# Residual add of the attention layer moved from the Vector engine to a DRAM copy of x plus an accumulating DMA, with PSUM evacuation on the Scalar engine

A Trainium2 kernel in raw Bass, reviewed for correctness before it was run.

## The reference

~~~python
import numpy as np
import jax
import jax.numpy as jnp
def _softmax(x, axis=-1):
    return jax.nn.softmax(x, axis=axis)
def _gelu(x):
    return jax.nn.gelu(x, approximate=True)
def _silu(x):
    return jax.nn.silu(x)
def _sigmoid(x):
    return jax.nn.sigmoid(x)
def _layernorm(x, axis=-1, eps=1e-5):
    m = jnp.mean(x, axis=axis, keepdims=True)
    v = jnp.var(x, axis=axis, keepdims=True)
    return (x - m) / jnp.sqrt(v + eps)
def _scatter_add(tgt, idx, src, axis=0):
    return tgt.at[idx].add(src)
def _segment_sum(src, seg, n):
    return jax.ops.segment_sum(src, seg, n)
kernel_name = 'mk_adj_preln_d1_adj_256_5315cd'
def setup_inputs(seed: int = 0):
    np.random.seed(seed)
    _w = jnp.asarray
    def _rec_inputs():
        import jax
        import jax.numpy as jnp
        _gk = jax.random.key(seed)
        x = -0.0005207 + 1.001 * jax.random.normal(jax.random.fold_in(_gk, 1), (8192, 256), jnp.float32)
        _a = jax.random.bernoulli(jax.random.fold_in(_gk, 2), 0.00390625, (8192, 8192))
        adj = _a.astype(jnp.int32)
        return x, adj
    x, adj = _rec_inputs()
    def _L0_gnn_setup():
        import jax, jax.numpy as jnp
        import numpy as np
        N, F_IN, F_OUT = (8192, 256, 256)
        ALPHA = 0.2
        NEG = -9000000000000000.0
        key = jax.random.key(seed)
        k1, k2, k3, k4, k5 = jax.random.split(key, 5)
        h = jax.random.normal(k1, (N, F_IN), dtype=jnp.float32)
        adj = jax.random.randint(k2, (N, N), 0, 2, dtype=jnp.int32)
        W_w = jax.random.normal(k3, (F_IN, F_OUT), dtype=jnp.float32) / np.sqrt(F_IN)
        W_b = jax.random.normal(k4, (F_OUT,), dtype=jnp.float32) * 0.01
        a = jax.random.normal(k5, (2 * F_OUT, 1), dtype=jnp.float32) / np.sqrt(2 * F_OUT)
        return {'h': h, 'adj': adj, 'W_w': W_w, 'W_b': W_b, 'a': a}
    _L0_gnn_all = _L0_gnn_setup()
    _L0_gnn_in = {k: v for k, v in _L0_gnn_all.items() if k in ('W_w', 'W_b', 'a', )}
    del _L0_gnn_all
    return {
        "x": x,
        "adj": adj,
        "L0_gnn_W_w": _L0_gnn_in["W_w"],
        "L0_gnn_W_b": _L0_gnn_in["W_b"],
        "L0_gnn_a": _L0_gnn_in["a"],
    }
def reference(x, adj, L0_gnn_W_w, L0_gnn_W_b, L0_gnn_a):
    import jax
    import jax.numpy as jnp
    def _L0_gnn_ref(h, adj, W_w, W_b, a):
        import jax, jax.numpy as jnp
        import numpy as np
        N, F_IN, F_OUT = (8192, 256, 256)
        ALPHA = 0.2
        NEG = -9000000000000000.0
        Wh = h @ W_w + W_b
        a1 = a[:F_OUT, 0]
        a2 = a[F_OUT:, 0]
        e = jax.nn.leaky_relu((Wh @ a1)[:, None] + (Wh @ a2)[None, :], negative_slope=ALPHA)
        attention = jnp.where(adj > 0, e, NEG)
        attention = jax.nn.softmax(attention, axis=1)
        h_prime = attention @ Wh
        return h_prime
    h = jnp.maximum(_layernorm(x, axis=-1), 0.0)
    x = x + _L0_gnn_ref(h, adj, L0_gnn_W_w, L0_gnn_W_b, L0_gnn_a)
    return x
_drawn_inputs = setup_inputs
def setup_inputs(seed=0):
    import zlib
    import numpy as np
    out = dict(_drawn_inputs(seed))
    spreads = {}
    factors = {'L0_gnn_W_b': 6.633}
    for name, (base, spread) in spreads.items():
        noise = np.random.default_rng([zlib.crc32(name.encode()), seed]).standard_normal(out[name].shape)
        drawn = base * np.exp(spread * noise) if base else spread * noise
        out[name] = jnp.asarray(drawn.astype(out[name].dtype))
    for name, factor in factors.items():
        out[name] = (out[name] * factor).astype(out[name].dtype)
    return out
~~~

## The kernel before

This version passed the check below.

~~~python
import concourse.bass as bass
from concourse import mybir
from contextlib import ExitStack
F32 = mybir.dt.float32
F16 = mybir.dt.float16
BF16 = mybir.dt.bfloat16
I32 = mybir.dt.int32
U8 = mybir.dt.uint8
ALU = mybir.AluOpType
ACT = mybir.ActivationFunctionType
AX = mybir.AxisListType
RMAX = bass.bass_isa.ReduceOp.max
RADD = bass.bass_isa.ReduceOp.add
P = 128
QP = 32
NQ = P // QP
SLOPE = 0.2
EPS = 1e-5
EXPONENT = 0x7F800000
HEADROOM = 2.0 ** 11
TOP_WEIGHT = 2.0 ** -2
SCALE = 2.0 ** 14
TINY = 2.0 ** -100
def gat_layer(nc, x, adj, W_w, W_b, a, out):
    N, F = x.shape
    F1 = F + 1
    F2 = F + 2
    NB = N // P
    R = 1024
    NS = N // R
    M = R // P
    H = M // 2
    NC = 4
    Y = NB // NC
    CW = Y // 4
    NI = Y // 2
    NK = NB // 2
    SETS = 8
    SQ = R // QP // SETS
    NSET = NC * SETS
    R8 = 12
    RING = 4
    KF = F // P
    XG = Y
    AHEAD = 2
    x_cols = x.rearrange("(a k w c e) f -> a k c w (e f)", a=NQ, k=NC, w=CW, c=QP)
    x_rows = x.rearrange("(s h m p) f -> s h p m f", h=2, m=H, p=P)
    out_rows = out.rearrange("(s h m p) f -> s h p m f", h=2, m=H, p=P)
    adj_v = adj.rearrange("(s n q r) (a k j) -> s n k a r q j", n=SETS, q=SQ, r=QP, a=NQ, k=NC)
    q_dram = nc.dram_tensor("q_rows", [NS, R], F32)
    q_store = q_dram.ap().rearrange("s r -> (s r)").rearrange("(a z c e) -> a c z e", a=NQ, z=NC * CW, c=QP)
    ctx = ExitStack()
    with ctx:
        def sb(name, shape, dt):
            return ctx.enter_context(nc.sbuf_tensor(name, shape, dt))
        def sem(name):
            return ctx.enter_context(nc.semaphore(name))
        X = sb("X", [P, NB + AHEAD, F2], F32)
        X16 = X[:, :, :].bitcast(F16).rearrange("p b (k f) -> p b k f", k=2)
        wh_s_t = X[:, AHEAD:AHEAD + NB, :]
        wh = X[:, AHEAD:AHEAD + NB, 0:F]
        wh_one = X[:, AHEAD:AHEAD + NB, 0:F1]
        s_in = X[:, AHEAD:AHEAD + NB, F]
        t_in = X[:, AHEAD:AHEAD + NB, F1]
        rows8 = sb("adj_rows8", [P, R8, SQ, 4 * QP * CW], U8)
        cols8 = sb("adj_cols8", [P, 2, CW, R, 4], U8)
        xr = sb("xr", [P, 2, H, F], F32)
        tiny = sb("tiny", [P, P], BF16)
        mean = sb("mean_wh", [P, F2], F16)
        r_j = sb("r_j", [P, NB], F32)
        c_j = sb("c_j", [P, NB], F32)
        sigma = sb("sigma", [P, 1], F32)
        rden = sb("rden", [P, M], F32)
        EB = 2 * RING
        work = sb("work", [P, 2 * RING * R + EB * R + R], F32)
        Wt = work[:, 0:2 * RING * R].rearrange("p (u e i) -> p u e i", u=RING, e=2)
        Et = work[:, 2 * RING * R:(2 * RING + EB) * R].bitcast(F16).rearrange("p (b k i) -> p b k i", b=EB, k=2)
        q_odd = sb("q_odd", [P, R], F32)
        q_bc = [work[:, (2 * RING + EB) * R:], q_odd[:, :]]
        x_in = work[:, 0:NB * F].rearrange("p (b f) -> p b f", b=NB)
        h = xr[:, 0, 0:2, :]
        hT = xr[:, 0, 2:4, :]
        prod = h[:, 0, :]
        a_row = hT
        Wx = q_odd[:, 0:KF * F2].rearrange("p (k f) -> p k f", k=KF)
        bias = q_odd[:, KF * F2:(KF + 1) * F2]
        ident = q_odd[:, (KF + 1) * F2:(KF + 1) * F2 + P]
        wh_sum = xr[:, 1, 0:2, :]
        small = xr[:, 1, 2:4, :].rearrange("p k f -> p (k f)")
        st = small[:, 0:96].rearrange("p (n v) -> p n v", n=XG)
        mv = small[:, 96:128].rearrange("p (n v) -> p n v", n=XG)
        rstd = small[:, 128:192]
        shift = small[:, 192:256]
        ones = small[:, 256:384]
        mean_hi = small[:, 384:512].bitcast(F16)
        t_j = sb("t_j", [P, NB], F32)
        z_j = sb("z_j", [P, NB], F32)
        q_j = sb("q_j", [P, NB], F32)
        ext = sb("ext", [P, 2], F32)
        top = sb("top", [P, 2], F32)
        sc = sb("sc", [P, 16], F32)
        acc = ctx.enter_context(nc.psum_tensor("acc", [P, M, 512], F32))
        ps_hT = [acc[:, 0, :], acc[:, 1, :]]
        ps_wh = [acc[:, 2, :], acc[:, 3, :]]
        ps_tot = acc[:, 4, :]
        s_par = sem("params_loaded")
        s_x = [sem(f"x_loaded{k}") for k in range(NB // XG)]
        s_rows = [sem(f"adj_loaded{k}") for k in range(R8)]
        s_qst = sem("q_stored")
        s_q = sem("q_loaded")
        s_xr = [sem(f"x_rows_loaded{k}") for k in range(2)]
        s_out = [sem(f"out_stored{k}") for k in range(2)]
        s_ident = sem("ident_step")
        s_wsq = sem("w_squares_in_partition")
        s_wsq_all = sem("w_squares_summed")
        s_wnorm = sem("w_norm_ready")
        s_var = sem("variance_ready")
        s_std = sem("std_ready")
        s_norm = sem("norm_factors_ready")
        s_ext = sem("extremes_ready")
        s_top = sem("extremes_of_all_ready")
        s_zt = sem("exponents_ready")
        s_exp = sem("exps_ready")
        s_qn = sem("q_ready")
        s_c = sem("column_factors_ready")
        s_tot = sem("sum_wh_in_psum")
        s_mean = sem("mean_wh_ready")
        s_chain = sem("vector_chain")
        s_bn = sem("bn_step")
        s_h = sem("h_ready")
        s_ht = sem("h_transposed")
        s_hT = sem("hT_ready")
        s_whp = sem("wh_in_psum")
        s_wh = sem("wh_ready")
        s_sum = sem("wh_summed")
        s_xhi = sem("x_hi_ready")
        s_X = sem("X_ready")
        s_T = sem("adj_transposed")
        s_W = sem("products_ready")
        s_M = sem("weights_ready")
        s_H = sem("weights_hi_ready")
        s_E = sem("weights_split")
        s_pe = sem("units_multiplied")
        s_fin = sem("acc_complete")
        s_rden = sem("rden_ready")
        s_ev = sem("acc_read")
        NPE = NK - 3
        block = ctx.enter_context(nc.Block())
        @block.sync
        def _(sp):
            for k in range(KF):
                sp.dma_start(Wx[:, k, 0:F], W_w[k * P:(k + 1) * P, :]).then_inc(s_par, 16)
            sp.dma_start(bias[:, 0:F], W_b.rearrange("(o f) -> o f", o=1).broadcast_to([P, F])).then_inc(s_par, 16)
            for k in range(2):
                sp.dma_start(a_row[:, k, :], a[k * F:(k + 1) * F, :].rearrange("f o -> o f").broadcast_to([P, F])).then_inc(s_par, 16)
            for k in range(NC):
                xk = x_in[:, k * Y:(k + 1) * Y, :].rearrange("p (w e) f -> p w (e f)", e=4)
                for q in range(NQ):
                    sp.dma_start(xk[QP * q:QP * (q + 1)], x_cols[q, k]).then_inc(s_x[k], 16)
            def load_q(s):
                sp.dma_start(q_bc[s % 2], q_dram.ap()[s:s + 1, :].broadcast_to([P, R])).then_inc(s_q, 16)
            def load_xr(s, half):
                sp.dma_start(xr[:, half], x_rows[s, half]).then_inc(s_xr[half], 16)
            def store(s, half):
                sp.dma_start(out_rows[s, half], xr[:, half]).then_inc(s_out[half], 16)
            sp.wait_ge(s_qn, 1)
            for q in range(NQ):
                sp.dma_start(q_store[q], q_j[QP * q:QP * (q + 1), :].rearrange("p (z e) -> p z e", e=4)).then_inc(s_qst, 16)
            sp.wait_ge(s_qst, 16 * NQ)
            load_q(0)
            sp.wait_ge(s_mean, 1)
            for s in range(NS):
                if s + 1 < NS:
                    sp.wait_ge(s_W, NK * s + 1)
                    load_q(s + 1)
                if s:
                    for half in range(2):
                        sp.wait_ge(s_ev, M * s - H * (1 - half))
                        store(s - 1, half)
                for half in range(2):
                    if s:
                        sp.wait_ge(s_out[half], 16 * s)
                    load_xr(s, half)
            for half in range(2):
                sp.wait_ge(s_ev, M * NS - H * (1 - half))
                store(NS - 1, half)
            for half in range(2):
                sp.wait_ge(s_out[half], 16 * NS)
        @block.gpsimd
        def _(pool):
            nc.gpsimd.memset(ident[:, :], 0.0).then_inc(s_ident, 1)
            pool.wait_ge(s_ident, 1)
            nc.gpsimd.affine_select(out=ident[:, :], in_=ident[:, :], compare_op=ALU.not_equal, fill=1.0, base=0,
                                    pattern=[[-1, P]], channel_multiplier=1).then_inc(s_ident, 1)
            pool.wait_ge(s_wsq, 1)
            nc.gpsimd.partition_all_reduce(sc[:, 1:2], sc[:, 0:1], P, RADD).then_inc(s_wsq_all, 1)
            def add_wh(b, k, first):
                pool.wait_ge(s_wh, b + 1)
                if first:
                    nc.gpsimd.tensor_copy(wh_sum[:, k, :], wh[:, b, :]).then_inc(s_sum, 1)
                else:
                    pool.wait_ge(s_sum, b - 1)
                    nc.gpsimd.tensor_tensor(wh_sum[:, k, :], wh_sum[:, k, :], wh[:, b, :], ALU.add).then_inc(s_sum, 1)
            def load_adj(n):
                if n >= R8:
                    pool.wait_ge(s_T, n - R8 + 1)
                s, k, m = n // NSET, n % NSET // SETS, n % SETS
                for q in range(NQ):
                    pool.dma_start(rows8[QP * q:QP * (q + 1), n % R8], adj_v[s, m, k, q]).then_inc(s_rows[n % R8], 16)
            for b in range(NB):
                add_wh(b, b % 2, b < 2)
                if b >= SETS and b % 4 == 0 and b // 4 - 2 < SETS:
                    load_adj(b // 4 - 2)
            pool.wait_ge(s_ext, 1)
            nc.gpsimd.partition_all_reduce(top[:, :], ext[:, :], P, RMAX).then_inc(s_top, 1)
            for n in range(SETS, NSET * NS):
                load_adj(n)
        @block.scalar
        def _(act):
            act.wait_ge(s_par, 16 * (KF + 3))
            nc.scalar.activation(h, Wx[:, :, 0:F], ACT.Square, accum_out=sc[:, 0:1]).then_inc(s_wsq, 1)
            act.wait_ge(s_wsq_all, 1)
            nc.scalar.activation(sc[:, 2:3], sc[:, 1:2], ACT.Sqrt, scale=float(F)).then_inc(s_wnorm, 1)
            def std(k):
                act.wait_ge(s_var, k + 1)
                v = rstd[:, k * XG:(k + 1) * XG]
                nc.scalar.activation(v, v, ACT.Sqrt).then_inc(s_std, 1)
            std(0)
            act.wait_ge(s_norm, 1)
            def normalise(b, k, first):
                if not first:
                    act.wait_ge(s_ht, b - 1)
                nc.scalar.activation(h[:, k, :], x_in[:, b, :], ACT.Relu, scale=rstd[:, bass.ds(b, 1)],
                                     bias=shift[:, bass.ds(b, 1)]).then_inc(s_h, 1)
            def copy_hT(b, k, first):
                act.wait_ge(s_ht, b + 1)
                if not first:
                    act.wait_ge(s_whp, b - 1)
                nc.scalar.copy(hT[:, k, :], ps_hT[k][:, 0:F]).then_inc(s_hT, 1)
            normalise(0, 0, True)
            normalise(1, 1, True)
            copy_hT(0, 0, True)
            normalise(2, 0, False)
            copy_hT(1, 1, True)
            def pairs(lo, hi):
                with act.Fori(lo, hi) as pair:
                    for k in range(2):
                        normalise(2 * pair + k + 1, (k + 1) % 2, False)
                        copy_hT(2 * pair + k, k, False)
            at_pair = 1
            for k in range(1, NB // XG):
                turn = k * XG // 2
                pairs(at_pair, turn - 2)
                std(k)
                pairs(turn - 2, turn - 1)
                act.wait_ge(s_norm, k + 1)
                at_pair = turn - 1
            pairs(at_pair, NB // 2 - 1)
            normalise(NB - 1, 1, False)
            copy_hT(NB - 2, 0, False)
            copy_hT(NB - 1, 1, False)
            def product(g, i):
                s, k = g // NC, NI * (g % NC) + i
                if k == 0:
                    act.wait_ge(s_q, 16 * s + 16)
                before = NK * s + k - RING
                if before >= 0:
                    act.wait_ge(s_E, before + 1)
                for e in range(2):
                    ins = nc.scalar.mul(Wt[:, i % RING, e, :], q_bc[s % 2], r_j[:, 2 * k + e:2 * k + e + 1])
                ins.then_inc(s_W, 1)
            def high(g, i):
                s, k = g // NC, NI * (g % NC) + i
                act.wait_ge(s_M, NK * s + k + 1)
                before = NK * s + k - RING
                if before >= 0:
                    row, u = before // NK, before % NK
                    if u >= NK - 2:
                        act.wait_ge(s_fin, M * row + M)
                    else:
                        act.wait_ge(s_pe, NPE * row + max(u, 1))
                at = 2 * (i % RING)
                nc.scalar.mul(Et[:, at:at + 2, 0, :], Wt[:, i % RING], SCALE).then_inc(s_H, 1)
            def x_high(k):
                for b in (2 * k, 2 * k + 1):
                    if b >= AHEAD:
                        act.wait_ge(s_X, b - AHEAD + 1)
                    nc.scalar.mul(X16[:, b, 0, 0:F1], wh_one[:, b, :], c_j[:, b:b + 1]).then_inc(s_xhi, 1)
            act.wait_ge(s_zt, 1)
            nc.scalar.activation(q_j[:, :], z_j[:, :], ACT.Exp, scale=1.0 - SLOPE)
            nc.scalar.activation(r_j[:, :], t_j[:, :], ACT.Exp, scale=1.0 - SLOPE)
            nc.scalar.activation(c_j[:, :], t_j[:, :], ACT.Exp, scale=SLOPE)
            nc.scalar.activation(sc[:, 6:7], sc[:, 5:6], ACT.Exp, scale=SLOPE)
            nc.scalar.activation(sc[:, 9:10], sc[:, 5:6], ACT.Exp, scale=1.0 - SLOPE).then_inc(s_exp, 1)
            act.wait_ge(s_exp, 1)
            act.wait_ge(s_c, 1)
            x_high(0)
            def between_rows(g):
                product(g, 5)
                high(g, 2)
            act.wait_ge(s_sum, NB)
            for i in range(RING):
                product(0, i)
            high(0, 0)
            for g in range(NC * NS):
                for i in range(NI):
                    later, at = divmod(NI * g + i + RING, NI)
                    if g and g % NC == 0 and i == 1:
                        between_rows(g)
                    if g and g % NC == 0 and i in (1, 2):
                        if i == 2:
                            high(g, 3)
                            product(g, 6)
                        continue
                    after, turn = divmod(NI * g + i + 1, NI)
                    if after < NC:
                        x_high(NI * after + turn)
                    if after < NC * NS:
                        high(after, turn)
                    if later < NC * NS:
                        product(later, at)
        @block.vector
        def _(dve):
            steps = [0]
            def step(ins):
                steps[0] += 1
                ins.then_inc(s_chain, 1)
                dve.wait_ge(s_chain, steps[0])
            dve.wait_ge(s_par, 16 * (KF + 3))
            dve.wait_ge(s_wsq, 1)
            for k in range(KF):
                for n in range(2):
                    step(nc.vector.tensor_tensor_reduce(out=prod, in0=Wx[:, k, 0:F], in1=a_row[:, n, :],
                                                        scale=1.0, scalar=0.0, op0=ALU.mult, op1=ALU.add,
                                                        accum_out=Wx[:, k, F + n:F + n + 1]))
            for n in range(2):
                step(nc.vector.tensor_tensor_reduce(out=prod, in0=bias[:, 0:F], in1=a_row[:, n, :],
                                                    scale=1.0, scalar=0.0, op0=ALU.mult, op1=ALU.add,
                                                    accum_out=bias[:, F + n:F + n + 1]))
            step(nc.vector.memset(ones, 1.0))
            step(nc.vector.memset(tiny[:, :], TINY))
            step(nc.vector.memset(mean[:, :], 0.0))
            step(nc.vector.tensor_reduce(sc[:, 3:4], bias[:, 0:F], AX.X, ALU.max, apply_absolute_value=True))
            def stats(b, n):
                nc.vector.bn_stats(st[:, n, :], x_in[:, b, :]).then_inc(s_bn, 1)
            def norm(k):
                cols = slice(k * XG, (k + 1) * XG)
                dve.wait_ge(s_bn, (k + 1) * XG)
                for n in range(XG):
                    ins = nc.vector.bn_aggr(mv[:, n, :], st[:, n, :])
                step(ins)
                nc.vector.tensor_scalar(rstd[:, cols], mv[:, :, 1], EPS, None, ALU.add).then_inc(s_var, 1)
                dve.wait_ge(s_std, k + 1)
                step(nc.vector.reciprocal(rstd[:, cols], rstd[:, cols]))
                ins = nc.vector.scalar_tensor_tensor(out=shift[:, cols], in0=mv[:, :, 0], scalar=-1.0, in1=rstd[:, cols],
                                                     op0=ALU.mult, op1=ALU.mult)
                ins.then_inc(s_norm, 1)
                dve.wait_ge(s_norm, k + 1)
            def add_bias(b, k):
                dve.wait_ge(s_whp, b + 1)
                nc.vector.tensor_tensor(wh_s_t[:, b, :], ps_wh[k][:, 0:F2], bias[:, :], ALU.add).then_inc(s_wh, 1)
            dve.wait_ge(s_x[0], 16 * NQ)
            for n in range(XG):
                stats(n, n)
            norm(0)
            for k in range(NB // XG):
                first, half, last = k * XG // 2, (2 * k + 1) * XG // 4, (k + 1) * XG // 2
                more = k + 1 < NB // XG
                if more:
                    dve.wait_ge(s_x[k + 1], 16 * NQ)
                for pair in range(first, half):
                    for n in range(2):
                        add_bias(2 * pair + n, n)
                    if more:
                        for n in range(4 * (pair - first), 4 * (pair - first) + 4):
                            stats((k + 1) * XG + n, n)
                if more:
                    norm(k + 1)
                with dve.Fori(half, last) as pair:
                    for n in range(2):
                        add_bias(2 * pair + n, n)
            dve.wait_ge(s_wh, NB)
            def transpose(g, m):
                n = SETS * g + m
                dve.wait_ge(s_rows[n % R8], 16 * NQ * (n // R8 + 1))
                if g > 1:
                    dve.wait_ge(s_M, NI * (g - 1))
                rows = cols8[:, g % 2, :, m * SQ * QP:(m + 1) * SQ * QP, :].rearrange("p w i e -> p w (i e)").bitcast(I32)
                nc.vector.transpose(rows.rearrange("p w (q r) -> p q w r", q=SQ),
                                    rows8[:, n % R8].bitcast(I32).rearrange("p q (w c) -> p q w c", w=CW)).then_inc(s_T, 1)
            step(nc.vector.tensor_copy(t_j[:, :], t_in))
            nc.vector.tensor_reduce(ext[:, 0:1], t_j[:, :], AX.X, ALU.max)
            step(nc.vector.tensor_reduce(sc[:, 4:5], t_j[:, :], AX.X, ALU.min))
            nc.vector.tensor_scalar(ext[:, 1:2], sc[:, 4:5], -1.0, None, ALU.mult).then_inc(s_ext, 1)
            for m in range(4):
                transpose(0, m)
            dve.wait_ge(s_top, 1)
            step(nc.vector.tensor_scalar(sc[:, 10:11], top[:, 0:1], -1.0, None, ALU.mult))
            step(nc.vector.tensor_scalar(z_j[:, :], s_in, sc[:, 10:11], top[:, 1:2], ALU.max, ALU.min))
            step(nc.vector.tensor_scalar(z_j[:, :], z_j[:, :], top[:, 1:2], None, ALU.subtract))
            step(nc.vector.tensor_scalar(t_j[:, :], t_j[:, :], top[:, 1:2], None, ALU.add))
            nc.vector.tensor_scalar(sc[:, 5:6], top[:, 0:1], top[:, 1:2], None, ALU.add).then_inc(s_zt, 1)
            step(nc.vector.memset(s_in, 1.0))
            dve.wait_ge(s_wnorm, 1)
            step(nc.vector.tensor_scalar(sc[:, 3:4], sc[:, 3:4], sc[:, 2:3], 1.0, ALU.add, ALU.max))
            dve.wait_ge(s_exp, 1)
            def inverse_power(o, v, top_value):
                step(nc.vector.tensor_scalar(o.bitcast(I32), v.bitcast(I32), EXPONENT, EXPONENT, ALU.bitwise_and, ALU.bitwise_xor))
                step(nc.vector.tensor_scalar(o, o, top_value, None, ALU.mult))
            inverse_power(sigma[:, :], sc[:, 9:10], TOP_WEIGHT)
            nc.vector.tensor_scalar(q_j[:, :], q_j[:, :], sigma[:, :], None, ALU.mult).then_inc(s_qn, 1)
            step(nc.vector.tensor_scalar(sc[:, 7:8], sc[:, 6:7], sc[:, 3:4], None, ALU.mult))
            inverse_power(sc[:, 8:9], sc[:, 7:8], HEADROOM)
            nc.vector.tensor_scalar(c_j[:, :], c_j[:, :], sc[:, 8:9], 2.0, ALU.mult, ALU.mult).then_inc(s_c, 1)
            dve.wait_ge(s_c, 1)
            for m in range(4, SETS):
                transpose(0, m)
            dve.wait_ge(s_tot, 1)
            step(nc.vector.tensor_scalar(sc[:, 11:12], sc[:, 8:9], 1.0 / N, None, ALU.mult))
            step(nc.vector.tensor_scalar(mean_hi, ps_tot[:, 0:F], sc[:, 11:12], None, ALU.mult))
            nc.vector.tensor_copy(mean[0:1, 0:F], mean_hi[0:1, :])
            nc.vector.tensor_copy(mean[0:1, F:F1], sc[0:1, 8:9])
            nc.vector.scalar_tensor_tensor(out=mean[QP:QP + 1, 0:F], in0=ps_tot[QP:QP + 1, 0:F], scalar=sc[QP:QP + 1, 11:12],
                                           in1=mean_hi[QP:QP + 1, :], op0=ALU.mult, op1=ALU.subtract).then_inc(s_mean, 1)
            dve.wait_ge(s_sum, NB)
            def weights(g, i):
                dve.wait_ge(s_W, NI * g + i + 1)
                dve.wait_ge(s_T, SETS * (g + 1))
                edges = cols8[:, g % 2, i // 2, :, 2 * (i % 2):2 * (i % 2) + 2].rearrange("p i e -> p e i")
                slot = Wt[:, i % RING]
                nc.vector.scalar_tensor_tensor(out=slot, in0=slot, scalar=sigma[:, 0:1], in1=edges,
                                               op0=ALU.max, op1=ALU.min).then_inc(s_M, 1)
            def low(g, i):
                dve.wait_ge(s_H, NI * g + i + 1)
                at = 2 * (i % RING)
                nc.vector.scalar_tensor_tensor(out=Et[:, at:at + 2, 1, :], in0=Wt[:, i % RING], scalar=SCALE,
                                               in1=Et[:, at:at + 2, 0, :], op0=ALU.mult, op1=ALU.subtract).then_inc(s_E, 1)
            def x_low(k):
                for b in (2 * k, 2 * k + 1):
                    dve.wait_ge(s_xhi, b + 1)
                    nc.vector.scalar_tensor_tensor(out=X16[:, b, 1, 0:F1], in0=wh_one[:, b, :], scalar=c_j[:, b:b + 1],
                                                   in1=X16[:, b, 0, 0:F1], op0=ALU.mult, op1=ALU.subtract).then_inc(s_X, 1)
            def finish(s, half):
                lo = H * half
                dve.wait_ge(s_fin, M * s + (lo + H))
                dve.wait_ge(s_xr[half], 16 * s + 16)
                nc.vector.reciprocal(rden[:, lo:lo + H], acc[:, lo:lo + H, F]).then_inc(s_rden, 1)
                dve.wait_ge(s_rden, 2 * s + (half + 1))
                for m in range(lo, lo + H):
                    nc.vector.scalar_tensor_tensor(out=xr[:, half, m - lo, :], in0=acc[:, m, 0:F], scalar=rden[:, m:m + 1],
                                                   in1=xr[:, half, m - lo, :], op0=ALU.mult, op1=ALU.add).then_inc(s_ev, 1)
            def unit_low(g, i):
                if g < NC:
                    x_low(NI * g + i)
                low(g, i)
            def turn(g, m):
                if g + 1 < NC * NS:
                    transpose(g + 1, m)
            def chunk(g):
                for i in range(NI - 1):
                    weights(g, i + 1)
                    unit_low(g, i)
                    turn(g, i)
                turn(g, NI - 1)
                if g + 1 < NC * NS:
                    weights(g + 1, 0)
                unit_low(g, NI - 1)
            def chunk_after_last(g):
                weights(g, 1)
                low(g, 0)
                turn(g, 0)
                weights(g, 2)
                low(g, 1)
                weights(g, 3)
                turn(g, 1)
                finish(g // NC - 1, 0)
                weights(g, 4)
                finish(g // NC - 1, 1)
                weights(g, 5)
                low(g, 2)
                turn(g, 2)
                low(g, 3)
                weights(g, 6)
                turn(g, 3)
                low(g, 4)
                turn(g, 4)
                weights(g, 7)
                low(g, 5)
                turn(g, 5)
                low(g, 6)
                turn(g, 6)
                turn(g, 7)
                weights(g + 1, 0)
                low(g, 7)
            weights(0, 0)
            for g in range(NC * NS):
                if g and g % NC == 0:
                    chunk_after_last(g)
                else:
                    chunk(g)
            for half in range(2):
                finish(NS - 1, half)
        @block.tensor
        def _(pe):
            pe.wait_ge(s_ident, 2)
            def transpose_h(b, k, first):
                pe.wait_ge(s_h, b + 1)
                if not first:
                    pe.wait_ge(s_hT, b - 1)
                for c in range(KF):
                    ins = nc.tensor.transpose(ps_hT[k][:, c * P:(c + 1) * P], h[:, k, c * P:(c + 1) * P], ident)
                ins.then_inc(s_ht, 1)
            def project(b, k, first):
                pe.wait_ge(s_hT, b + 1)
                if not first:
                    pe.wait_ge(s_wh, b - 1)
                for c in range(KF):
                    ins = nc.tensor.matmul(ps_wh[k][:, 0:F2], hT[:, k, c * P:(c + 1) * P], Wx[:, c, :],
                                           start=(c == 0), stop=(c == KF - 1))
                ins.then_inc(s_whp, 1)
            transpose_h(0, 0, True)
            transpose_h(1, 1, True)
            project(0, 0, True)
            transpose_h(2, 0, False)
            project(1, 1, True)
            with pe.Fori(1, NB // 2 - 1) as pair:
                for k in range(2):
                    transpose_h(2 * pair + k + 1, (k + 1) % 2, False)
                    project(2 * pair + k, k, False)
            transpose_h(NB - 1, 1, False)
            project(NB - 2, 0, False)
            project(NB - 1, 1, False)
            pe.wait_ge(s_sum, NB)
            for k in range(2):
                ins = nc.tensor.matmul(ps_tot[:, 0:F], ones, wh_sum[:, k, :], start=(k == 0), stop=(k == 1))
            ins.then_inc(s_tot, 1)
            pe.wait_ge(s_mean, 1)
            def part(m, k, e, n, last=False):
                return nc.tensor.matmul(acc[:, m, 0:F1], Et[:, 2 * (k % RING) + e, 1 if n == 2 else 0, m * P:(m + 1) * P],
                                        X16[:, 2 * k + e, 1 if n == 1 else 0, 0:F1], start=False, stop=last)
            def first_units(s, first):
                pe.wait_ge(s_E, NK * s + 2)
                if first:
                    pe.wait_ge(s_X, 4)
                for m in range(M):
                    if not first:
                        pe.wait_ge(s_ev, M * s + (m + 1 - M))
                    nc.tensor.matmul(acc[:, m, 0:F1], tiny[:, :], mean[:, 0:F1], start=True, stop=False)
                    for k in range(2):
                        for e in range(2):
                            for n in range(3):
                                ins = part(m, k, e, n)
                ins.then_inc(s_pe, 1)
            def unit(s, k, first):
                pe.wait_ge(s_E, NK * s + (k + 1))
                if first:
                    pe.wait_ge(s_X, 2 * k + 2)
                for e in range(2):
                    for m in range(M):
                        for n in range(3):
                            ins = part(m, k, e, n)
                ins.then_inc(s_pe, 1)
            def last_units(s, first):
                pe.wait_ge(s_E, NK * s + NK)
                if first:
                    pe.wait_ge(s_X, NB)
                for m in range(M):
                    for k in range(NK - 2, NK):
                        for e in range(2):
                            for n in range(3):
                                ins = part(m, k, e, n, k == NK - 1 and e == 1 and n == 2)
                    ins.then_inc(s_fin, 1)
            def super_row(s, first):
                first_units(s, first)
                for k in range(2, NK - 2):
                    unit(s, k, first)
                last_units(s, first)
            super_row(0, True)
            with pe.Fori(1, NS) as s:
                super_row(s, False)
_INS = ["x", "adj", "L0_gnn_W_w", "L0_gnn_W_b", "L0_gnn_a"]
def kernel(**inputs):
    import numpy as np
    import concourse.bacc as bacc
    from concourse.bass_utils import run_bass_kernel_spmd
    nc = bacc.Bacc("TRN2", target_bir_lowering=False, num_devices=1)
    arrays, args = {}, []
    for name in _INS:
        arr = np.ascontiguousarray(inputs[name])
        arrays[f"in_{name}"] = arr
        args.append(nc.dram_tensor(f"in_{name}", arr.shape, mybir.dt.from_np(arr.dtype), kind="ExternalInput").ap())
    out = nc.dram_tensor("out", arrays["in_x"].shape, F32, kind="ExternalOutput").ap()
    gat_layer(nc, *args, out)
    r = run_bass_kernel_spmd(nc, [arrays], core_ids=[0])
    return r.results[0]["out"]
~~~

## The change

The change takes the final scale-and-add off the Vector engine. The sync queue copies `x` into `out` DRAM to DRAM, the Vector engine computes only the reciprocals of the denominators, and the Scalar engine scales each PSUM bank into `xr`. The GpSimd queue then adds `xr` onto `out` with an accumulating DMA. The residual no longer has to be loaded into SBUF, and the Vector engine loses eight wide PSUM passes per super-row.

~~~diff
--- before.py
+++ after.py
@@ -107,10 +107,10 @@
         s_x = [sem(f"x_loaded{k}") for k in range(NB // XG)]
         s_rows = [sem(f"adj_loaded{k}") for k in range(R8)]
         s_qst = sem("q_stored")
         s_q = sem("q_loaded")
-        s_xr = [sem(f"x_rows_loaded{k}") for k in range(2)]
-        s_out = [sem(f"out_stored{k}") for k in range(2)]
+        s_copy = sem("x_copied_to_out")
+        s_out = [sem(f"out_added{k}") for k in range(2)]
         s_ident = sem("ident_step")
         s_wsq = sem("w_squares_in_partition")
         s_wsq_all = sem("w_squares_summed")
         s_wnorm = sem("w_norm_ready")
@@ -158,12 +158,10 @@
                 for q in range(NQ):
                     sp.dma_start(xk[QP * q:QP * (q + 1)], x_cols[q, k]).then_inc(s_x[k], 16)
             def load_q(s):
                 sp.dma_start(q_bc[s % 2], q_dram.ap()[s:s + 1, :].broadcast_to([P, R])).then_inc(s_q, 16)
-            def load_xr(s, half):
-                sp.dma_start(xr[:, half], x_rows[s, half]).then_inc(s_xr[half], 16)
-            def store(s, half):
-                sp.dma_start(out_rows[s, half], xr[:, half]).then_inc(s_out[half], 16)
+            def copy_x(s, half):
+                sp.dma_start(out_rows[s, half], x_rows[s, half]).then_inc(s_copy, 16)
             sp.wait_ge(s_qn, 1)
             for q in range(NQ):
                 sp.dma_start(q_store[q], q_j[QP * q:QP * (q + 1), :].rearrange("p (z e) -> p z e", e=4)).then_inc(s_qst, 16)
             sp.wait_ge(s_qst, 16 * NQ)
@@ -172,21 +170,11 @@
             for s in range(NS):
                 if s + 1 < NS:
                     sp.wait_ge(s_W, NK * s + 1)
                     load_q(s + 1)
-                if s:
-                    for half in range(2):
-                        sp.wait_ge(s_ev, M * s - H * (1 - half))
-                        store(s - 1, half)
                 for half in range(2):
-                    if s:
-                        sp.wait_ge(s_out[half], 16 * s)
-                    load_xr(s, half)
-            for half in range(2):
-                sp.wait_ge(s_ev, M * NS - H * (1 - half))
-                store(NS - 1, half)
-            for half in range(2):
-                sp.wait_ge(s_out[half], 16 * NS)
+                    copy_x(s, half)
+            sp.wait_ge(s_copy, 16 * 2 * NS)
         @block.gpsimd
         def _(pool):
             nc.gpsimd.memset(ident[:, :], 0.0).then_inc(s_ident, 1)
             pool.wait_ge(s_ident, 1)
@@ -212,10 +200,21 @@
                 if b >= SETS and b % 4 == 0 and b // 4 - 2 < SETS:
                     load_adj(b // 4 - 2)
             pool.wait_ge(s_ext, 1)
             nc.gpsimd.partition_all_reduce(top[:, :], ext[:, :], P, RMAX).then_inc(s_top, 1)
+            def add_out(s, half):
+                pool.wait_ge(s_copy, 16 * 2 * (s + 1))
+                pool.wait_ge(s_ev, M * s + H * (half + 1))
+                pool.dma_start(out_rows[s, half], xr[:, half], accum_op=ALU.add).then_inc(s_out[half], 16)
             for n in range(SETS, NSET * NS):
                 load_adj(n)
+                if n > NSET and n % NSET == 2 * SETS + 6:
+                    for half in range(2):
+                        add_out(n // NSET - 1, half)
+            for half in range(2):
+                add_out(NS - 1, half)
+            for half in range(2):
+                pool.wait_ge(s_out[half], 16 * NS)
         @block.scalar
         def _(act):
             act.wait_ge(s_par, 16 * (KF + 3))
             nc.scalar.activation(h, Wx[:, :, 0:F], ACT.Square, accum_out=sc[:, 0:1]).then_inc(s_wsq, 1)
@@ -280,8 +279,14 @@
                     else:
                         act.wait_ge(s_pe, NPE * row + max(u, 1))
                 at = 2 * (i % RING)
                 nc.scalar.mul(Et[:, at:at + 2, 0, :], Wt[:, i % RING], SCALE).then_inc(s_H, 1)
+            def scale(s, half):
+                if s:
+                    act.wait_ge(s_out[half], 16 * s)
+                act.wait_ge(s_rden, 2 * s + (half + 1))
+                for m in range(H * half, H * half + H):
+                    nc.scalar.mul(xr[:, half, m - H * half, :], acc[:, m, 0:F], rden[:, m:m + 1]).then_inc(s_ev, 1)
             def x_high(k):
                 for b in (2 * k, 2 * k + 1):
                     if b >= AHEAD:
                         act.wait_ge(s_X, b - AHEAD + 1)
@@ -296,8 +301,10 @@
             act.wait_ge(s_c, 1)
             x_high(0)
             def between_rows(g):
                 product(g, 5)
+                for half in range(2):
+                    scale(g // NC - 1, half)
                 high(g, 2)
             act.wait_ge(s_sum, NB)
             for i in range(RING):
                 product(0, i)
@@ -318,8 +325,10 @@
                     if after < NC * NS:
                         high(after, turn)
                     if later < NC * NS:
                         product(later, at)
+            for half in range(2):
+                scale(NS - 1, half)
         @block.vector
         def _(dve):
             steps = [0]
             def step(ins):
@@ -439,17 +448,12 @@
                 for b in (2 * k, 2 * k + 1):
                     dve.wait_ge(s_xhi, b + 1)
                     nc.vector.scalar_tensor_tensor(out=X16[:, b, 1, 0:F1], in0=wh_one[:, b, :], scalar=c_j[:, b:b + 1],
                                                    in1=X16[:, b, 0, 0:F1], op0=ALU.mult, op1=ALU.subtract).then_inc(s_X, 1)
-            def finish(s, half):
+            def reciprocals(s, half):
                 lo = H * half
                 dve.wait_ge(s_fin, M * s + (lo + H))
-                dve.wait_ge(s_xr[half], 16 * s + 16)
                 nc.vector.reciprocal(rden[:, lo:lo + H], acc[:, lo:lo + H, F]).then_inc(s_rden, 1)
-                dve.wait_ge(s_rden, 2 * s + (half + 1))
-                for m in range(lo, lo + H):
-                    nc.vector.scalar_tensor_tensor(out=xr[:, half, m - lo, :], in0=acc[:, m, 0:F], scalar=rden[:, m:m + 1],
-                                                   in1=xr[:, half, m - lo, :], op0=ALU.mult, op1=ALU.add).then_inc(s_ev, 1)
             def unit_low(g, i):
                 if g < NC:
                     x_low(NI * g + i)
                 low(g, i)
@@ -472,11 +476,11 @@
                 weights(g, 2)
                 low(g, 1)
                 weights(g, 3)
                 turn(g, 1)
-                finish(g // NC - 1, 0)
+                reciprocals(g // NC - 1, 0)
                 weights(g, 4)
-                finish(g // NC - 1, 1)
+                reciprocals(g // NC - 1, 1)
                 weights(g, 5)
                 low(g, 2)
                 turn(g, 2)
                 low(g, 3)
@@ -498,9 +502,9 @@
                     chunk_after_last(g)
                 else:
                     chunk(g)
             for half in range(2):
-                finish(NS - 1, half)
+                reciprocals(NS - 1, half)
         @block.tensor
         def _(pe):
             pe.wait_ge(s_ident, 2)
             def transpose_h(b, k, first):
~~~

## The check

The check is the build for the chip, then a run in the instruction-level simulator with its race detector on. The run must end, and the outputs must be finite and agree with the reference within bounds. The ways it can end:

A. it passes
B. a data race: two accesses to the same memory (SBUF, PSUM or DRAM) that nothing orders, a PSUM bank conflict among them
C. a semaphore race: a wait that different increments can meet, or an increment or clear that is not ordered with a wait and can change what the wait sees
D. deadlock or hang: instructions wait on each other for ever, whether the build finds the cycle, the simulator stops, or the run times out
E. NaN or inf turns up in an output or on the way
F. wrong values: finite, but they differ from the reference by more than the check allows
G. a read of memory that was never written or still holds another tile's data, or an access out of bounds
H. the build refuses the kernel: no space, an operand or instruction that the hardware rules do not allow, or a check of the builder such as low-precision accumulation
I. the chip stops the program with an error

## The review, before the run

Sizes: NS=8, M=8, H=4, NC=4, NI=8, NK=32, NSET=32, R8=12.

**`acc` banks.** `scale` waits `s_rden >= 2*s + half + 1`. That increment comes from a reciprocal which itself waited `s_fin >= M*s + lo + H`, so the Scalar reads follow the matmuls. While Scalar reads banks 0-3, the second reciprocal reads banks 4-7. PE reopens bank m only after `pe.wait_ge(s_ev, M * s + (m + 1 - M))`, and `s_ev` now comes from Scalar alone, in order. No bank conflict found.

**`rden`.** `reciprocals(s+1)` needs `s_fin` of row s+1. PE reaches that only after `first_units(s+1)` has waited for all eight `s_ev` of row s. Safe.

**`xr`.** `scale(s, half)` waits `s_out[half] >= 16*s`, and `add_out` waits `s_ev >= M*s + H*(half+1)`. Each `s_out[half]` therefore has only one DMA in flight. The early aliases in `xr` (`h`, `hT`, `wh_sum`, `small`) are dead before the first `s_rden`, through `s_tot`, `s_mean` and PE order. All four F-wide slices of a half are written before the DMA reads them.

**Counts.** `n > NSET and n % NSET == 22` holds at n = 54, 86, ..., 246, giving rows 0 to 6. Row 7 follows the loop. `s_out` ends at 128, `s_copy` at 256 and `s_ev` at 64, and the final waits match.

**Deadlock.** `load_adj(32(s+1)+22)` needs `s_T >= 32(s+1)+11`, which includes `turn(g, 2)`. That comes after both reciprocals in `chunk_after_last`. `product(g, 5)` is issued before `scale`, so `weights(g, 5)` cannot starve. `high(g, 2)` needs `weights(g, 2)`, already issued, and `s_fin`. No cycle found.

**Build and numerics.** The accumulating DMA is issued from GpSimd, the only side that allows it, and both sides are fp32 with matching `[128, 4, 256]` shapes. `scalar.mul` with a `[P,1]` operand is already used by `product`. The sum is still fp32 `x + acc*rden`.

**`s_copy`, the place that deserves the least trust.** All 16 copies increment one semaphore: `sp.dma_start(out_rows[s, half], x_rows[s, half]).then_inc(s_copy, 16)`. GpSimd waits on intermediate values: `pool.wait_ge(s_copy, 16 * 2 * (s + 1))`. For this to prove that row s has landed, no copy of row s+1 may increment before that wait is met.

Nothing enforces this. SP issues row s+1 after `sp.wait_ge(s_W, NK * s + 1)` with its own next s. That shows the products have begun and the earlier `load_q` has landed, but says nothing of the previous copies. `add_out(s)` runs in the middle of row s+1, so row s+1's copies are normally already issued.

The last rows are plainer still. Iteration 6 issues `copy_x(6, 0..1)`, and iteration 7 has no wait, so `copy_x(7, 0..1)` follows at once. Four DMAs are then in flight on one semaphore. The wait for 224 in `add_out(6)` can be met by 192 from earlier rows plus 32 drawn from any mixture of the four.

The Trainium skill's page "DMA: Bandwidth & Descriptors" says that DMAs on one issuing engine do not complete in FIFO order. It also says that two in-flight DMAs sharing a semaphore can meet a wait meant for the first. If that happens, the accumulate reads `out` before `x` has landed, or the late copy overwrites the sum.

The version before never relied on such an order. `s_xr` and `s_out` were per half, and each DMA was waited for before the next on its semaphore. `s_rows` has one semaphore per slot, `s_x` one per chunk, and `load_q` is serialised through `s_W`.

In simulated time each copy is issued at least a whole row early, so the values would probably be right. A detector that reasons about which increments can meet a wait should still object. It would pass only if it treats one queue's DMAs as ordered. The same hole might instead be reported as a data race on `out`.

Chances: A 24%, B 8%, C 57%, D 2%, E 1%, F 2%, G 1%, H 4%, I 1%.

Forecast: C

## The result

The version failed with a semaphore race.

~~~text
SemaphoreRace: Pool (I-577) waits for semaphore $119 x_copied_to_out >= 32, which can be met by SP (I-83) (incremented it to 16), SP (I-84) (incremented it to 32) and also by SP (I-87) (incremented it to 48), SP (I-88) (incremented it to 64): on hardware the wait may pass after either.
~~~

## The repair

A later version passed the same check. Against the failing version:

~~~diff
--- before.py
+++ after.py
@@ -173,7 +173,7 @@
                     load_q(s + 1)
                 for half in range(2):
                     copy_x(s, half)
-            sp.wait_ge(s_copy, 16 * 2 * NS)
+                sp.wait_ge(s_copy, 16 * 2 * (s + 1))
         @block.gpsimd
         def _(pool):
             nc.gpsimd.memset(ident[:, :], 0.0).then_inc(s_ident, 1)
~~~

## Why

The fault lies in two lines that do not fit together. SP issues every copy of `x` on one semaphore: `sp.dma_start(out_rows[s, half], x_rows[s, half]).then_inc(s_copy, 16)`. GpSimd reads an intermediate count of that semaphore as proof that one particular row has landed: `pool.wait_ge(s_copy, 16 * 2 * (s + 1))`.

The message can be counted out. The increments to 16 and 32 are the first two on `s_copy`, so I-83 and I-84 are `copy_x(0, 0)` and `copy_x(0, 1)`. The increments to 48 and 64, I-87 and I-88, are the two copies of row 1. A Pool wait on `s_copy` for 32 occurs only in `add_out(0, half)`, where `16 * 2 * (0 + 1)` is 32. Both halves wait for that value, and the message does not say which of them I-577 is.

SP enters its second trip through `sp.wait_ge(s_W, NK * s + 1)`, which is 33 there. That wait proves that the Scalar engine has formed a product of row 1. It says nothing about the row 0 copies: nothing which that product depends on waits on `s_copy`, and `load_q(1)`, the last SP transfer it depends on, was issued before them.

In the failing version SP itself waits on `s_copy` only once, at the end, for 256. So nothing makes the row 0 copies land before the row 1 copies are issued and begin to count. A value of 32 can then be reached with increments from row 1 while part of row 0 is missing. The accumulating DMA that follows could read `out` before `x` is there, or a late copy could overwrite the sum.

Rows 1 to 6 have the same hole; the wait for row 7 asks for 256, the whole total. Rows 6 and 7 lack even the `s_W` wait between them, because the last trip skips the `if s + 1 < NS` branch. The message names the first pair of rows.

The repair moves the closing wait into the loop as `sp.wait_ge(s_copy, 16 * 2 * (s + 1))`. SP now issues row s+1 only after it has seen 32(s+1). At that moment only the copies of rows 0 to s have been issued, and that value is their whole total, so all of them have landed.

From then on any value of at least 32(s+1) implies that row s is in `out`, whenever GpSimd comes to look. The two copies of one row may still overlap, because the wait asks for the full increment of both. This is a cure, since it supplies the missing order.

The repair can add no deadlock of its own. The copies depend on nothing but SP's own issue, so the new wait always ends. In the last trip it asks for 256, so the old closing wait is kept.

The diff shows that one line and the later version passed the same check. The lines for `s_ev`, `s_rden`, `s_out`, `xr` and the PSUM banks did not change and have nothing to do with the failure. The evidence does not show whether the failing version would have given right values, nor what the added waits cost in time.

## On a chip

On a chip the wait could in principle pass early. The Trainium skill's page "DMA: Bandwidth & Descriptors" reports that with two DMAs in flight on one semaphore the later one's early completions can fill the count, and stale data was then seen. Here the accumulate also waits for `s_ev` of its row, which by the code comes about a super-row of compute after the copies are issued, so harm needs a very late copy; no chip run is shown.

## The review in hindsight

The deciding step was to ask what SP knows when it issues the next row: "but says nothing of the previous copies". With the per-half semaphores of the earlier version as the contrast, that led to letter C, and the tool named the same semaphore and instructions of the same pair of lines.

One sentence states the condition too strictly, if the wait is taken as met when GpSimd passes it: "no copy of row s+1 may increment before that wait is met". The real need is that no copy of row s+1 counts before all copies of row s have landed. The repaired version still lets row s+1 be copied before GpSimd reaches its wait, and it passes.

The review also called rows 6 and 7 "plainer still", which is right about the missing order. It did not say there that `add_out(6)` also waits for `s_ev` of row 6 before its DMA. That wait leaves about a super-row between the copies of row 6 and the accumulate, so damage there too needs a very late copy. The tool reported rows 0 and 1, whose copies are separated by an `s_W` wait that does not help.

## What to carry to other kernels

When a change puts several DMAs on one semaphore and another engine waits for an intermediate count, ask whether the issuer has seen the earlier total before it issues the next DMA. Order that comes from elapsed time, or from a wait on an unrelated semaphore, does not count. Look for an issuer that waits for each total before going on, as in the repair here, or for a semaphore of its own for each DMA in flight, as the skill page advises; the kernel's other waits still have to be checked.
